# Cross-attention followed by a capacity-routed mixture of feed-forward experts

A Trainium2 kernel in raw Bass, and a series of changes to it. Each change is traced through the code, then its result is given.

The kernel runs attention, routing and experts in turn, with every engine's program written by hand and ordered by semaphore counts. Attention is a software pipeline over blocks: slot t runs four groups per block, while `behind` lets later stages work on earlier groups, and PSUM banks such as `bk_a`, `bk_b` and `bk_x` are handed from the tensor engine to the scalar and vector engines and back. Most operands are split into a float16 high part, copied by one engine, and a low part, the difference, so that a product is three matmuls. The experts phase loops over rounds of 16 blocks and over pairs of experts, gathering the next round's rows through one-hot matmuls while the current round's projections run. Each buffer or bank is reused after waits whose counts show, directly or through other engines' waits, that its readers have finished.

## The inputs

The reference program's inputs, by name, type and shape:

~~~text
x: float32 [64, 128, 128]
ctx_1024: float32 [64, 120, 128]
fside_1x1xSxS2_0: float32 [1, 1, 128, 120]
L0_xattn_Wq: float32 [1024, 128]
L0_xattn_Wk: float32 [1024, 128]
L0_xattn_Wv: float32 [1024, 128]
L0_xattn_Wp: float32 [128, 1024]
L0_ffn_gate_w: float32 [8, 128]
L0_ffn_w_gate: float32 [8, 512, 128]
L0_ffn_w_up: float32 [8, 512, 128]
L0_ffn_w_down: float32 [8, 128, 512]
~~~

## The kernel

This version passes the check below. Parts that the changes do not touch are left out, as marked.

~~~python
from contextlib import ExitStack
import concourse.bass as bass
from concourse import mybir
ALU = mybir.AluOpType
ACT = mybir.ActivationFunctionType
AX = mybir.AxisListType.X
F32 = mybir.dt.float32
F16 = mybir.dt.float16
U32 = mybir.dt.uint32
EPS = 1e-5
WSCALE = 16.0
FRONT = 5
DRAIN = 3
def cross_attention_moe_kernel(nc, x, ctx_t, bias, wqkv_t, wp_t, gate_t, ffn_w, out):
    S, B, D = x.shape
    K = ctx_t.shape[2]
    HD = wqkv_t.shape[1] // 3
    PAIRS = wp_t.shape[1]
    H = 2 * PAIRS
    DH = HD // H
    GROUPS = 4
    GH = H // GROUPS
    GP = PAIRS // GROUPS
    E = gate_t.shape[1]
    I = ffn_w.shape[1] // (3 * E)
    CAP = S // E * 2
    WCH = ffn_w.shape[1] // B
    SCORE = float(D) ** -0.5 / (WSCALE * WSCALE)
    assert S == 128 and D == 128 and DH == 64 and B % 16 == 0 and CAP == 32
    QK = GP * (S + K)
    OW = DH + 1
    with ExitStack() as ctx:
        def sb(name, shape, dt):
            return ctx.enter_context(nc.sbuf_tensor(name, shape, dt))
        def sem(name):
            return ctx.enter_context(nc.semaphore(name))
# ... lines 37 to 50 left out
def attention(nc, v):
    x, ctx_t, bias, wqkv_t, wp_t, gate_t, ffn_w = (v[n] for n in (
        "x", "ctx_t", "bias", "wqkv_t", "wp_t", "gate_t", "ffn_w"))
    S, B, D, K, HD, H, DH, E = (v[n] for n in ("S", "B", "D", "K", "HD", "H", "DH", "E"))
    PAIRS, GROUPS, GH, GP, WCH, SCORE, QK, OW = (v[n] for n in (
# ... lines 56 to 58 left out
    with ExitStack() as ctx:
        def sb(name, shape, dt):
            return ctx.enter_context(nc.sbuf_tensor(name, shape, dt))
        def two(name, shape, dt):
            return [sb(f"{name}{i}", shape, dt) for i in range(2)]
        def bank(name):
            return ctx.enter_context(nc.psum_tensor(name, [128, 512], F32))
# ... lines 66 to 123 left out
        def live(b):
            return not isinstance(b, int) or 0 <= b < B
        def upto(count):
            return min(count, B) if isinstance(count, int) else count
        def some(count):
            return not isinstance(count, int) or count > 0
        def alone(eng):
            eng.nop(nofuse=True)
        def slots(eng, slot, end=last, loop_end=loop_end, first=first):
            for t in range(first, FRONT):
                slot(t, t % 2)
            with eng.Fori(FRONT, loop_end - 1, 2) as t:
                slot(t, FRONT % 2)
                slot(t + 1, (FRONT + 1) % 2)
            for t in range(loop_end, end):
                slot(t, t % 2)
        def behind(t, g, k):
            return t - 1 + (g - k) // GROUPS, (g - k) % GROUPS
# ... lines 142 to 144 left out
            def slot(t, par):
                if some(t * 48):
                    sp.wait_ge(loaded, t * 48)
                sp.dma_start(x_sb[:, t, :], x[:, t, :]).then_inc(loaded, 16)
                if some(t - 1):
                    sp.wait_ge(ctx_ready, t - 1)
                sp.dma_start(ctx_f[par][:, :], ctx_t[:, t, :]).then_inc(loaded, 16)
                if some(t - 1):
                    sp.wait_ge(ffnw_ready, t - 1)
                src = ffn_w[:, bass.ds(t * WCH, WCH)] if not isinstance(t, int) else ffn_w[:, t * WCH:(t + 1) * WCH]
                sp.dma_start(wst[par][:, :], src).then_inc(loaded, 16)
            slots(sp, slot, end=B, first=0)
        @block.gpsimd
        def _(pool):
# ... lines 159 to 162 left out
            for i in range(2):
                pool.memset(v_hi[i][:, :, DH:OW], 1.0).then_inc(const_ready, 1)
            pool.wait_ge(pool_chain, 1)
            pool.affine_select(out=ident[:, :], in_=ident[:, :], compare_op=ALU.not_equal, fill=1.0,
# ... lines 167 to 170 left out
            def split(src, hi, lo, done):
                pool.tensor_copy(hi, src).then_inc(pool_chain, 1)
                return lambda: pool.tensor_tensor(lo, src, hi, ALU.subtract).then_inc(done, 1)
            def slot(t, par):
                c = chain(t)
# ... lines 176 to 184 left out
                if live(t + 1):
                    pool.wait_ge(loaded, (t + 2) * 48)
                    if some(4 * t):
                        pool.wait_ge(v_written, 4 * t)
                    i = (par + 1) % 2
                    alone(pool)
                    pool.tensor_copy(ctx_hi[i][:, :], ctx_f[i][:, :]).then_inc(pool_chain, 1)
                    pool.wait_ge(pool_chain, c[1])
                    pool.tensor_tensor(ctx_lo[i][:, :], ctx_f[i][:, :], ctx_hi[i][:, :],
                                       ALU.subtract).then_inc(ctx_ready, 1)
                if live(t):
                    if some(t):
# ... lines 197 to 203 left out
                    pool.wait_ge(pool_chain, c[3])
                    pool.tensor_tensor(ffn_lo[:, at], wsc[:, :], ffn_hi[:, at], ALU.subtract).then_inc(ffnw_ready, 1)
                if live(t - 3):
                    pool.wait_ge(xn2_ready, t - 2)
# ... lines 208 to 210 left out
                    pool.tensor_tensor(xg_lo[:, t - 3, :], xn2[:, :], xg_hi[:, t - 3, :],
                                       ALU.subtract).then_inc(xg_ready, 1)
            def chain(t):
                def before(t, lag, each):
                    return each * (t - lag) if not isinstance(t, int) else each * min(max(t - lag, 0), B)
                c = 1 + before(t, -1, 1) if not isinstance(t, int) else 1 + (t + 1)
                c = c + before(t, -1, 1) + before(t, 0, 2) + before(t, 3, 1)
                out = [c + 1]
                for part, k in ((t + 1, 1), (t, 2), (t - 3, 1)):
                    for _ in range(k):
                        out.append(out[-1] + (1 if live(part) else 0))
                return out
            slots(pool, slot)
        @block.scalar
        def _(act):
            act.dma_start(w_f[:, :], wqkv_t).then_inc(loaded_w, 16)
            act.dma_start(bias_sb[:, :], bias).then_inc(loaded_b, 16)
            act.dma_start(wp_sb[:, :, :], wp_t).then_inc(loaded_b, 16)
            act.dma_start(gate_sb[:, :], gate_t).then_inc(loaded_b, 16)
            act.wait_ge(loaded_w, 16)
            nc.scalar.activation(w_hi[:, :], w_f[:, :], ACT.Copy, scale=WSCALE).then_inc(w_hi_ready, 1)
            def step(t, par, g):
                n = 4 * (t - 1) + g
                b1, g1 = behind(t, g, 1)
                if live(b1):
                    act.wait_ge(pT_written, 4 * b1 + g1 + 1)
                    if some(4 * b1 + g1 - 1):
                        act.wait_ge(pv_written, 4 * b1 + g1 - 1)
                    nc.scalar.copy(pT_hi[g1 % 2][0:K, :, :].rearrange("p a b -> p (a b)"),
                                   bk_t[0:K, :]).then_inc(pT_hi_ready, 1)
                if live(t - 1):
                    act.wait_ge(neg_ready, n + 1)
                    if some(n - 1):
                        act.wait_ge(pT_written, n - 1)
                    for i in range(GH):
                        e = nc.scalar.activation(probs[g % 2][:, i, :], neg[g % 2][:, i, :], ACT.Exp,
                                                 bias=negmax[g % 2][:, i:i + 1], scale=-1.0)
                    e.then_inc(probs_ready, 1)
                if live(t):
                    act.wait_ge(qk_written, 4 * t + g + 1)
                    if some(4 * (t - 2) + g + 1):
                        act.wait_ge(scores_written, 4 * (t - 2) + g + 1)
                    nc.scalar.copy(qk_hi[par][:, g, :], bk_a[:, 0:QK]).then_inc(qk_hi_ready, 1)
                if g == GROUPS - 1 and live(t - 3):
                    act.wait_ge(logits_written, t - 2)
                    if live(t):
                        act.wait_ge(v_written, 4 * t + g + 1)
                    nc.scalar.copy(logits[:, t - 3, :], bk_b[:, 256:256 + E]).then_inc(logits_ready, 1)
                if live(t):
                    act.wait_ge(v_written, 4 * t + g + 1)
                    if some(4 * (t - 2) + g + 1):
                        act.wait_ge(pv_written, 4 * (t - 2) + g + 1)
                    nc.scalar.copy(v_hi[par][0:K, GH * g:GH * (g + 1), 0:DH],
                                   bk_b[0:K, 0:GH * DH].rearrange("p (a b) -> p a b", a=GH)).then_inc(v_hi_ready, 1)
                b3, g3 = behind(t, g, 3)
                if g == 2:
                    if live(t + 1):
                        act.wait_ge(xT_written, t + 2)
                    if live(t - 3):
                        act.wait_ge(x2T_written, t - 2)
                if live(b3):
                    act.wait_ge(oT_written, 4 * b3 + g3 + 1)
                    if some(4 * b3 + g3 - 1):
                        act.wait_ge(proj_written, 4 * b3 + g3 - 1)
                    nc.scalar.copy(oT[g3 % 2][:, :, :].rearrange("p a b -> p (a b)"),
                                   bk_x[:, 0:GP * S]).then_inc(oT_ready, 1)
                if g == 2 and live(t - 3):
                    if some(t - 3):
                        act.wait_ge(logits_written, t - 3)
                    nc.scalar.copy(x2T[:, :], bk_x[:, 384:512]).then_inc(x2T_ready, 1)
                if g == 2 and live(t + 1):
                    if some(4 * t):
                        act.wait_ge(qk_written, 4 * t)
                    nc.scalar.copy(xT_hi[(par + 1) % 2][:, :], bk_x[:, 256:384]).then_inc(xT_hi_ready, 1)
            slots(act, lambda t, par: [step(t, par, g) for g in range(GROUPS)])
        @block.vector
        def _(dve):
            dve.wait_ge(loaded_b, 48)
            nc.vector.tensor_scalar(bias_sb[:, :], bias_sb[:, :], 1.0 / SCORE, None,
                                    ALU.mult).then_inc(bias_ready, 1)
            dve.wait_ge(w_hi_ready, 1)
            nc.vector.scalar_tensor_tensor(out=w_lo[:, :], in0=w_f[:, :], scalar=WSCALE, in1=w_hi[:, :],
                                           op0=ALU.mult, op1=ALU.subtract).then_inc(w_ready, 1)
            dve.wait_ge(bias_ready, 1)
            dve.wait_ge(const_ready, 7)
            def chain(t):
                if not isinstance(t, int):
                    return (t + 1) + (t - 3) + 4 * (t - 1) - 2
                part = lambda lag: min(max(t - lag, 0), B)
                return part(-1) + part(3) + max(min(4 * (t - 1) - 2, 4 * B), 0)
            def step(t, par, g, c):
                n = 4 * (t - 1) + g
                if live(t - 1):
                    dve.wait_ge(scores_written, n + 1)
                    if some(n - 1):
                        dve.wait_ge(probs_ready, n - 1)
                    alone(dve)
                    for i in range(GH):
                        r = nc.vector.tensor_tensor_reduce(
                            out=neg[g % 2][:, i, :], in0=bk_s[i % 2][:, (i // 2) * K:(i // 2 + 1) * K],
                            in1=bias_sb[:, :], scale=-SCORE, scalar=3.0e38, op0=ALU.add, op1=ALU.min,
                            accum_out=negmax[g % 2][:, i:i + 1])
                    r.then_inc(neg_ready, 1)
                if g == 0 and live(t - 3):
                    dve.wait_ge(proj_written, 4 * (t - 3) + 4)
                    nc.vector.tensor_tensor(x_sb[:, t - 3, :], x_sb[:, t - 3, :], bk_y[:, 0:D],
                                            ALU.add).then_inc(x1_ready, 1)
                    dve.wait_ge(x1_ready, t - 2)
                    alone(dve)
                    nc.vector.bn_stats(stats[:, 1, :], x_sb[:, t - 3, :]).then_inc(dve_chain, 1)
                    c = c + 1
                if g == 0 and live(t + 1):
                    dve.wait_ge(loaded, (t + 2) * 48)
                    alone(dve)
                    nc.vector.bn_stats(stats[:, 0, :], x_sb[:, t + 1, :]).then_inc(dve_chain, 1)
                    c = c + 1
                if g == 0:
                    if some(c):
                        dve.wait_ge(dve_chain, c)
                    if some(t + 1):
                        dve.wait_ge(rstd_ready, t + 1)
                    parts = [k for k, b in ((0, t + 1), (1, t - 3)) if live(b)]
                    alone(dve)
                    for k in parts:
                        a = nc.vector.bn_aggr(mv[:, k, :], stats[:, k, :])
                    a.then_inc(stats_ready, 1)
                b1, g1 = behind(t, g, 1)
                if live(b1):
                    dve.wait_ge(pT_hi_ready, 4 * b1 + g1 + 1)
                    if some(4 * b1 + g1 - 1):
                        dve.wait_ge(pv_written, 4 * b1 + g1 - 1)
                    nc.vector.tensor_tensor(pT_lo[g1 % 2][0:K, :, :].rearrange("p a b -> p (a b)"), bk_t[0:K, :],
                                            pT_hi[g1 % 2][0:K, :, :].rearrange("p a b -> p (a b)"),
                                            ALU.subtract).then_inc(pT_lo_ready, 1)
                b2, g2 = behind(t, g, 2)
                if live(b2):
                    dve.wait_ge(pv_written, 4 * b2 + g2 + 1)
                    o = bk_o[:, 0:GH * OW].rearrange("p (a b) -> p a b", a=GH)
                    nc.vector.reciprocal(rsum[:, :], o[:, :, DH]).then_inc(dve_chain, 1)
                    c = c + 1
                    if some(c):
                        dve.wait_ge(dve_chain, c)
                    if some(4 * b2 + g2 - 1):
                        dve.wait_ge(oT_written, 4 * b2 + g2 - 1)
                    nc.vector.scalar_tensor_tensor(
                        out=o_sb[g2 % 2][:, :, :], in0=o[:, :, 0:DH], scalar=1.0 / WSCALE,
                        in1=rsum[:, :].rearrange("p (a b) -> p a b", b=1).to_broadcast([S, GH, DH]),
                        op0=ALU.mult, op1=ALU.mult).then_inc(o_ready, 1)
                if live(t):
                    dve.wait_ge(qk_hi_ready, 4 * t + g + 1)
                    if some(4 * (t - 2) + g + 1):
                        dve.wait_ge(scores_written, 4 * (t - 2) + g + 1)
                    nc.vector.tensor_tensor(qk_lo[par][:, g, :], bk_a[:, 0:QK], qk_hi[par][:, g, :],
                                            ALU.subtract).then_inc(qk_lo_ready, 1)
                    dve.wait_ge(v_hi_ready, 4 * t + g + 1)
                    if some(4 * (t - 2) + g + 1):
                        dve.wait_ge(pv_written, 4 * (t - 2) + g + 1)
                    nc.vector.tensor_tensor(v_lo[par][0:K, GH * g:GH * (g + 1), :],
                                            bk_b[0:K, 0:GH * DH].rearrange("p (a b) -> p a b", a=GH),
                                            v_hi[par][0:K, GH * g:GH * (g + 1), 0:DH],
                                            ALU.subtract).then_inc(v_lo_ready, 1)
                if g == 1:
                    dve.wait_ge(rstd_ready, t + 2)
                    if live(t + 1):
                        dve.wait_ge(xT_written, t + 1)
                        nc.vector.tensor_scalar(xn[:, :], x_sb[:, t + 1, :], mv[:, 0, 0:1], rstd[:, 0:1],
                                                ALU.subtract, ALU.mult).then_inc(xn_ready, 1)
                    if live(t - 3):
                        if some(t - 3):
# ... lines 380 to 382 left out
                        nc.vector.tensor_scalar(xn2[:, :], x_sb[:, t - 3, :], mv[:, 1, 0:1], rstd[:, 1:2],
                                                ALU.subtract, ALU.mult).then_inc(xn2_ready, 1)
                if g == 2 and live(t + 1):
                    dve.wait_ge(xT_hi_ready, t + 2)
                    if some(4 * t):
                        dve.wait_ge(qk_written, 4 * t)
                    i = (par + 1) % 2
                    nc.vector.tensor_tensor(xT_lo[i][:, :], bk_x[:, 256:384], xT_hi[i][:, :],
                                            ALU.subtract).then_inc(xT_lo_ready, 1)
                return c
            def slot(t, par):
                c = chain(t)
                for g in range(GROUPS):
                    c = step(t, par, g, c)
            slots(dve, slot)
        @block.tensor
        def _(pe):
            pe.wait_ge(const_ready, 7)
            pe.wait_ge(loaded_b, 48)
            def product(out, lhs, rhs, **kw):
                (lh, ll), (rh, rl) = lhs, rhs
                nc.tensor.matmul(out, lh, rh, start=True, stop=False)
                nc.tensor.matmul(out, ll, rh, start=False, stop=False)
                return nc.tensor.matmul(out, lh, rl, start=False, stop=True)
            def step(t, par, g):
                n = 4 * (t - 1) + g
                if live(t - 1):
                    p1 = (par + 1) % 2
                    pe.wait_ge(qk_lo_ready, n + 1)
                    if some(n):
                        pe.wait_ge(neg_ready, n)
                    for j in range(GP):
                        for lo_q, lo_k in ((0, 0), (1, 0), (0, 1)):
                            for h in range(2):
# ... lines 417 to 419 left out
                                m = nc.tensor.matmul(bk_s[h][:, j * K:(j + 1) * K], q, k,
                                                     start=lo_q + lo_k == 0, stop=lo_k == 1)
                    m.then_inc(scores_written, 1)
                b1, g1 = behind(t, g, 1)
                if live(b1):
# ... lines 425 to 431 left out
                if live(b2):
                    p2 = (par + 1) % 2 if g >= 2 else par
                    pe.wait_ge(pT_lo_ready, 4 * b2 + g2 + 1)
                    pe.wait_ge(v_lo_ready, 4 * b2 + g2 + 1)
                    if some(4 * b2 + g2):
                        pe.wait_ge(o_ready, 4 * b2 + g2)
                    for i in range(GH):
# ... lines 439 to 442 left out
                        m = nc.tensor.matmul(bk_o[:, i * OW:(i + 1) * OW], pl, v_hi[p2][0:K, h, :], start=False, stop=True)
                    m.then_inc(pv_written, 1)
                if live(t):
                    if g == 0:
                        if some(1):
                            pe.wait_ge(w_ready, 1)
                        pe.wait_ge(xT_lo_ready, t + 1)
                        pe.wait_ge(ctx_ready, t + 1)
                    if some(4 * t + g):
                        pe.wait_ge(qk_lo_ready, 4 * t + g)
                    xT = xT_hi[par][:, :], xT_lo[par][:, :]
                    cT = ctx_hi[par][:, :], ctx_lo[par][:, :]
                    for j in range(GP):
                        for base, at, wide, r in ((0, j * S, S, xT), (HD, GP * S + j * K, K, cT)):
                            c = base + 2 * DH * (GP * g + j)
                            w = w_hi[:, c:c + 2 * DH], w_lo[:, c:c + 2 * DH]
                            m = product(bk_a[:, at:at + wide], w, r)
                    m.then_inc(qk_written, 1)
                if g == 0:
                    if some(upto(t - 3)):
                        pe.wait_ge(logits_ready, upto(t - 3))
                if live(t):
                    if some(4 * t + g):
                        pe.wait_ge(v_lo_ready, 4 * t + g)
                if g == GROUPS - 1 and live(t - 3):
                    pe.wait_ge(x2T_ready, t - 2)
                    nc.tensor.matmul(bk_b[:, 256:256 + E], x2T[:, :], gate_sb[:, :],
                                     start=True, stop=True).then_inc(logits_written, 1)
                if live(t):
                    c = 2 * HD + GH * DH * g
                    product(bk_b[0:K, 0:GH * DH], cT, (w_hi[:, c:c + GH * DH], w_lo[:, c:c + GH * DH])
                            ).then_inc(v_written, 1)
                b3, g3 = behind(t, g, 3)
                if live(b3) or g == 2:
                    if some(4 * b3 + g3 if live(b3) else 0):
                        pe.wait_ge(oT_ready, 4 * b3 + g3 if live(b3) else 0)
                    if g == 3:
                        if some(t + 2 if live(t + 1) else 0):
                            pe.wait_ge(xT_lo_ready, t + 2 if live(t + 1) else 0)
                        if some(t - 2 if live(t - 3) else 0):
                            pe.wait_ge(x2T_ready, t - 2 if live(t - 3) else 0)
                    if g == 2:
                        if some(t + 1 if live(t) else 0):
                            pe.wait_ge(xT_lo_ready, t + 1 if live(t) else 0)
                        if some(t - 3 if live(t - 3) else 0):
                            pe.wait_ge(x2T_ready, t - 3 if live(t - 3) else 0)
                        if live(t + 1):
                            pe.wait_ge(xn_ready, t + 2)
                            nc.tensor.transpose(bk_x[:, 256:384], xn[:, :], ident[:, :]).then_inc(xT_written, 1)
                        if live(t - 3):
                            pe.wait_ge(xn2_ready, t - 2)
                            nc.tensor.transpose(bk_x[:, 384:512], xn2[:, :], ident[:, :]).then_inc(x2T_written, 1)
                if live(b3):
                    pe.wait_ge(o_ready, 4 * b3 + g3 + 1)
                    for j in range(GP):
                        m = nc.tensor.transpose(bk_x[:, j * S:(j + 1) * S],
                                                o_sb[g3 % 2][:, 2 * j:2 * j + 2, :].rearrange("p a b -> p (a b)"),
                                                ident[:, :])
                    m.then_inc(oT_written, 1)
                b4, g4 = behind(t, g, 4)
                if live(b4):
                    pe.wait_ge(oT_ready, 4 * b4 + g4 + 1)
                    if g4 == 0:
                        if some(b4):
                            pe.wait_ge(x1_ready, b4)
                    for j in range(GP):
                        m = nc.tensor.matmul(bk_y[:, 0:D], oT[g4 % 2][:, j, :], wp_sb[:, GP * g4 + j, :],
                                             start=(g4 == 0 and j == 0), stop=(g4 == GROUPS - 1 and j == GP - 1))
                    m.then_inc(proj_written, 1)
            slots(pe, lambda t, par: [step(t, par, g) for g in range(GROUPS)])
def routing(nc, v):
    S, B, E, CAP, WSCALE_ = v["S"], v["B"], v["E"], v["CAP"], WSCALE
    logits, ident, pick, gain, sem = (v[n] for n in ("logits", "ident", "pick", "gain", "sem"))
    R = B // 16
    with ExitStack() as ctx:
        def sb(name, shape, dt):
            return ctx.enter_context(nc.sbuf_tensor(name, shape, dt))
# ... lines 520 to 530 left out
        bk_aff = ctx.enter_context(nc.psum_tensor("bk_aff", [128, R, S], F32))
# ... lines 532 to 536 left out
        def _(act):
            act.wait_ge(shifted_ready, 1)
            nc.scalar.activation(weights[:, :, :], shifted[:, :, :], ACT.Exp).then_inc(exp_ready, 1)
        @block.tensor
        def _(pe):
            pe.wait_ge(aff_ready, 1)
            for r in range(R):
                m = nc.tensor.transpose(bk_aff[:, r, :], aff[:, r, :, :, :].rearrange("p a b c -> p (a b c)"),
                                        ident[:, :])
            m.then_inc(aff_written, 1)
        @block.vector
        def _(dve):
            count = [0]
            def done(instruction):
                count[0] += 1
                instruction.then_inc(chain, 1)
                dve.wait_ge(chain, count[0])
            def over_experts(a):
                return a.rearrange("p (a b) -> p a b", b=1).to_broadcast([S, B, E])
            done(nc.vector.tensor_reduce(top[:, :], logits[:, :, :], AX, ALU.max))
            nc.vector.tensor_tensor(shifted[:, :, :], logits[:, :, :], over_experts(top[:, :]),
                                    ALU.subtract).then_inc(shifted_ready, 1)
            dve.wait_ge(exp_ready, 1)
            done(nc.vector.tensor_reduce(total[:, :], weights[:, :, :], AX, ALU.add))
# ... lines 561 to 587 left out
def experts(nc, v):
    S, B, D, E, I, CAP = (v[n] for n in ("S", "B", "D", "E", "I", "CAP"))
    x_sb, xg_hi, xg_lo, ffn_hi, ffn_lo, ident, iota, pick, gain, out, sem = (v[n] for n in (
        "x_sb", "xg_hi", "xg_lo", "ffn_hi", "ffn_lo", "ident", "iota", "pick", "gain", "out", "sem"))
    R = B // 16
    M = 4
    T = M * 4 * CAP
    IC = I // 128
    UP, DOWN = E * I, 2 * E * I
    with ExitStack() as ctx:
        def sb(name, shape, dt):
            return ctx.enter_context(nc.sbuf_tensor(name, shape, dt))
        def two(name, shape, dt):
            return [sb(f"{name}{i}", shape, dt) for i in range(2)]
        def bank(name, dt=F32):
            return ctx.enter_context(nc.psum_tensor(name, [128, 2048 // mybir.dt.size(dt)], dt))
# ... lines 604 to 626 left out
        def some(count):
            return not isinstance(count, int) or count > 0
        def each_quad(eng, quad):
            quad(0)
            with eng.Fori(1, M, 1) as m:
                quad(m)
        def rounds(eng, step, combine):
            def one(r, gather, scatter):
                for e in range(2):
                    step(r, e, e, gather)
                    if scatter and e == 0:
                        combine(r - 1)
                with eng.Fori(2, E - 1, 2) as e:
                    step(r, e, 0, gather)
                    step(r, e + 1, 1, gather)
# ... lines 642 to 645 left out
            if R > 1:
                one(R - 1, False, True)
        def quad_of(e, odd):
            if isinstance(e, int):
                return e // 2
            return (e - odd) // 2
        block = ctx.enter_context(nc.Block())
        @block.sync
        def _(sp):
            for r in range(R):
                sp.wait_ge(out_ready, M * (r + 1))
                sp.dma_start(out[:, 16 * r:16 * (r + 1), :], x_sb[:, 16 * r:16 * (r + 1), :]).then_inc(stored, 16)
            sp.wait_ge(stored, 16 * R)
        @block.tensor
        def _(pe):
            pe.wait_ge(ident_ready, 1)
            bk_h16 = bk_h[:, :].bitcast(F16)
            def scattered(r1, e):
                if not (isinstance(e, int) and e == 0):
                    if some(M * (r1 - 1)):
                        pe.wait_ge(out_ready, M * (r1 - 1))
            def turn(r1, m, e):
                a = 4 * r1 + m
                pe.wait_ge(hot_t_ready, a + 1)
                if some(a):
                    pe.wait_ge(hot_ready, a)
                scattered(r1, e)
                for e in range(E):
                    t = nc.tensor.transpose(bk_h16[:, e * 128:(e + 1) * 128], hot_t[:, e, :], ident_h[:, :])
                t.then_inc(hot_written, 1)
            def gather(r1, m, q, e):
                a = 4 * (4 * r1 + m) + q
                pe.wait_ge(hot_ready, 4 * r1 + m + 1)
                if some(a):
                    pe.wait_ge(x_in_ready, a)
                scattered(r1, e)
                rhs = hot[:, :, q * CAP:(q + 1) * CAP]
                b = 16 * r1 + 4 * m + q
                nc.tensor.matmul(bk_x[:, 0:E * CAP], xg_hi[:, b, :], rhs, start=True, stop=True)
                nc.tensor.matmul(bk_x[:, E * CAP:2 * E * CAP], xg_lo[:, b, :], rhs,
                                 start=True, stop=True).then_inc(gather_written, 1)
            def quad(m):
                turn(0, m, 0)
                for q in range(4):
                    gather(0, m, q, 0)
            def projections(r, e, n, ic):
                k = IC * n + ic
                if ic == 0:
                    pe.wait_ge(x_in_ready, 16 * (r + 1))
                par = r % 2
                for bk, written, free, base in ((bk_g, gate_written, silu_ready, 0), (bk_u, up_written, hid_f_ready, UP)):
                    if some(k - 1):
                        pe.wait_ge(free, k - 1)
                    at = bass.ds(base + e * I + ic * 128, 128)
                    o = bk[ic % 2][:, :]
                    hi, lo = x_in[:, par, 0, e, :], x_in[:, par, 1, e, :]
                    nc.tensor.matmul(o, ffn_hi[:, at], hi, start=True, stop=False)
                    nc.tensor.matmul(o, ffn_lo[:, at], hi, start=False, stop=False)
                    nc.tensor.matmul(o, ffn_hi[:, at], lo, start=False, stop=True).then_inc(written, 1)
            def down(n, e, par):
                pe.wait_ge(hid_lo_ready, IC * (n + 1))
                if some(n):
                    pe.wait_ge(y_f_ready, n)
                for m in range(M):
                    for ic in range(IC):
                        at = bass.ds(DOWN + e * I + ic * D, D)
                        o = bk_y[:, m * D:(m + 1) * D]
                        hh, hl = (hid[i][par][:, ic, m * 128:(m + 1) * 128] for i in range(2))
                        nc.tensor.matmul(o, hh, ffn_hi[:, at], start=ic == 0, stop=False)
                        nc.tensor.matmul(o, hl, ffn_hi[:, at], start=False, stop=False)
                        t = nc.tensor.matmul(o, hh, ffn_lo[:, at], start=False, stop=ic == IC - 1)
                t.then_inc(down_written, 1)
            def step(r, e, odd, with_gather):
                n = E * r + e
                m = quad_of(e, odd)
                projections(r, e, n, 0)
                if with_gather and odd:
                    gather(r + 1, m, 1, e)
                projections(r, e, n, 1)
                if with_gather:
                    gather(r + 1, m, 2, e) if odd else turn(r + 1, m, e)
                if not (isinstance(n, int) and n == 0):
                    before = e - 1 if not isinstance(e, int) or e > 0 else E - 1
                    if isinstance(e, int) and e == 1 or not isinstance(e, int):
                        if some(M * r):
                            pe.wait_ge(out_ready, M * r)
                    down(n - 1, before, 1 - odd)
                if with_gather:
                    gather(r + 1, m, 3 if odd else 0, e)
                projections(r, e, n, 2)
                projections(r, e, n, 3)
            def combine(r):
                pe.wait_ge(y_lo_ready, E * (r + 1))
                pe.wait_ge(y_f_ready, E * (r + 1))
                if not isinstance(r, int) or r < R - 1:
                    if not isinstance(r, int) or r + 2 < R:
                        pe.wait_ge(x_in_ready, 16 * (r + 2) + 1)
                        pe.wait_ge(hot_ready, 4 * (r + 2) + 1)
                    else:
                        pe.wait_ge(x_in_ready, 16 * R)
                        pe.wait_ge(hot_ready, 4 * R)
                pe.wait_ge(back_ready, M * (r + 1))
                for m in range(M):
                    for e in range(E):
                        for i in range(2):
                            for q in range(4):
                                rows = slice(32 * q, 32 * (q + 1))
                                t = nc.tensor.matmul(bk_q[q][:, m * D:(m + 1) * D], back[rows, m, e, :],
                                                     y[i][rows, e, m, :], start=e + i == 0,
                                                     stop=(e == E - 1 and i == 1))
                t.then_inc(scatter_written, 1)
            each_quad(pe, quad)
# ... lines 758 to 761 left out
        def _(act):
            def x_in_part(r1, m, q):
                a = 4 * (4 * r1 + m) + q
                act.wait_ge(gather_written, a + 1)
                if some(IC * E * (r1 - 1)):
                    act.wait_ge(up_written, IC * E * (r1 - 1))
                for i in range(2):
                    c = nc.scalar.copy(x_in[:, r1 % 2, i, :, bass.ds(m * 128 + q * CAP, CAP)],
                                       bk_x[:, i * E * CAP:(i + 1) * E * CAP].rearrange("p (a b) -> p a b", a=E))
                c.then_inc(x_in_ready, 1)
            def quad(m):
                for q in range(4):
                    x_in_part(0, m, q)
            def gate(n, ic):
                k = IC * n + ic
                act.wait_ge(gate_written, k + 1)
                if some(k - 1):
                    act.wait_ge(hid_f_ready, k - 1)
                nc.scalar.activation(silu[ic % 2][:, :], bk_g[ic % 2][:, :], ACT.Silu,
                                     scale=1.0 / WSCALE).then_inc(silu_ready, 1)
            def hid_hi(n, ic, par):
                k = IC * n + ic
                act.wait_ge(hid_f_ready, k + 1)
                nc.scalar.copy(hid[0][par][:, ic, :], hid_f[ic % 2][:, :]).then_inc(hid_hi_ready, 1)
            def y_hi(n, e):
                act.wait_ge(y_f_ready, n + 1)
                nc.scalar.copy(y[0][:, e, :, :].rearrange("p a b -> p (a b)"), y_f[:, :]).then_inc(y_hi_ready, 1)
            def step(r, e, odd, with_gather):
                n = E * r + e
                m = quad_of(e, odd)
                first = isinstance(n, int) and n == 0
                gate(n, 0)
                if not first:
                    hid_hi(n - 1, IC - 1, 1 - odd)
                if with_gather and odd:
                    x_in_part(r + 1, m, 1)
                gate(n, 1)
                hid_hi(n, 0, odd)
                if with_gather:
                    for q in (2, 3) if odd else (0,):
                        x_in_part(r + 1, m, q)
                gate(n, 2)
                hid_hi(n, 1, odd)
                if not first:
                    if isinstance(e, int) and e == 1 or not isinstance(e, int):
                        if some(r):
                            act.wait_ge(scatter_written, r)
                    y_hi(n - 1, e - 1 if not isinstance(e, int) or e > 0 else E - 1)
                gate(n, 3)
                hid_hi(n, 2, odd)
            each_quad(act, quad)
            rounds(act, step, lambda r: None)
            hid_hi(E * R - 1, IC - 1, 1)
            y_hi(E * R - 1, E - 1)
        @block.gpsimd
        def _(pool):
            pool.tensor_copy(ident_h[:, :], ident[:, :]).then_inc(ident_ready, 1)
            def hid_lo(n, ic, par):
                k = IC * n + ic
                pool.wait_ge(hid_hi_ready, k + 1)
                nc.gpsimd.tensor_tensor(hid[1][par][:, ic, :], hid_f[ic % 2][:, :], hid[0][par][:, ic, :],
                                        ALU.subtract).then_inc(hid_lo_ready, 1)
            def y_lo(n, e):
                pool.wait_ge(y_hi_ready, n + 1)
                part = [y[i][:, e, :, :].rearrange("p a b -> p (a b)") for i in range(2)]
                nc.gpsimd.tensor_tensor(part[1], y_f[:, :], part[0], ALU.subtract).then_inc(y_lo_ready, 1)
            def step(r, e, odd, with_gather):
                n = E * r + e
                first = isinstance(n, int) and n == 0
                if not first:
                    hid_lo(n - 1, IC - 1, 1 - odd)
                for ic in range(2):
                    hid_lo(n, ic, odd)
                if not first:
                    y_lo(n - 1, e - 1 if not isinstance(e, int) or e > 0 else E - 1)
                hid_lo(n, 2, odd)
            rounds(pool, step, lambda r: None)
            hid_lo(E * R - 1, IC - 1, 1)
            y_lo(E * R - 1, E - 1)
        @block.vector
        def _(dve):
            iota_e = iota[:, :].rearrange("p (a b) -> p a b", a=1).to_broadcast([128, E, S])
            def one_hot(dst, quad):
                return nc.vector.tensor_tensor(
                    dst, iota_e,
                    pick[:, quad, :].rearrange("p (a b) -> p a b", b=1).to_broadcast([128, E, S]), ALU.is_equal)
            def hot_rows(r1, m):
                a = 4 * r1 + m
                if some(a):
                    dve.wait_ge(hot_written, a)
                one_hot(hot_t[:, :, :], a).then_inc(hot_t_ready, 1)
            def hot_columns(r1, m):
                a = 4 * r1 + m
                dve.wait_ge(hot_written, a + 1)
                if some(4 * a):
                    dve.wait_ge(gather_written, 4 * a)
                nc.vector.tensor_copy(hot[:, :, :].rearrange("p a b -> p (a b)"),
                                      bk_h[:, :].bitcast(F16)).then_inc(hot_ready, 1)
            def quad(m):
                hot_rows(0, m)
                hot_columns(0, m)
            def hidden(n, ic):
                k = IC * n + ic
                dve.wait_ge(silu_ready, k + 1)
                dve.wait_ge(up_written, k + 1)
                if some(k - 1):
                    dve.wait_ge(hid_lo_ready, k - 1)
                nc.vector.tensor_tensor(hid_f[ic % 2][:, :], bk_u[ic % 2][:, :], silu[ic % 2][:, :],
                                        ALU.mult).then_inc(hid_f_ready, 1)
            def gated(n, r, e):
                dve.wait_ge(down_written, n + 1)
                if some(n):
                    dve.wait_ge(y_lo_ready, n)
                nc.vector.tensor_tensor(
                    y_f[:, :].rearrange("p (a b) -> p a b", a=M), bk_y[:, :].rearrange("p (a b) -> p a b", a=M),
                    gain[:, bass.ds(M * r, M), e].rearrange("p (a b) -> p a b", b=1).to_broadcast([128, M, D]),
                    ALU.mult).then_inc(y_f_ready, 1)
            def step(r, e, odd, with_gather):
                n = E * r + e
                m = quad_of(e, odd)
                if with_gather and not odd:
                    hot_rows(r + 1, m)
                hidden(n, 0)
                hidden(n, 1)
                if with_gather and not odd:
                    hot_columns(r + 1, m)
                if not (isinstance(n, int) and n == 0):
                    if isinstance(e, int) and e == 0:
                        gated(n - 1, r - 1, E - 1)
                    else:
                        gated(n - 1, r, e - 1)
                hidden(n, 2)
                if odd:
                    if some(r):
                        dve.wait_ge(scatter_written, r)
                    one_hot(back[:, m, :, :], M * r + m).then_inc(back_ready, 1)
                hidden(n, 3)
            def combine(r):
                dve.wait_ge(scatter_written, r + 1)
                for q in range(4):
                    at = x_sb[:, bass.ds(16 * r, 16), :].rearrange("p (a b) d -> p a b d", b=4)[:, :, q, :]
                    nc.vector.scalar_tensor_tensor(
                        out=at, in0=bk_q[q][:, :].rearrange("p (a b) -> p a b", a=M), scalar=1.0 / WSCALE,
                        in1=at, op0=ALU.mult, op1=ALU.add).then_inc(out_ready, 1)
# ... lines 906 to 909 left out
def kernel(x, ctx_1024, fside_1x1xSxS2_0, L0_xattn_Wq, L0_xattn_Wk, L0_xattn_Wv, L0_xattn_Wp,
# ... lines 911 to 934 left out
    args = [nc.dram_tensor(name, a.shape, mybir.dt.from_np(a.dtype), kind="ExternalInput").ap()
            for name, a in arrays.items()]
    out = nc.dram_tensor("out", arrays["x"].shape, F32, kind="ExternalOutput").ap()
# ... lines 938 to 941 left out
~~~

## The check

Each version is built for the chip and then run in the instruction-level simulator with its race detector on. The run must end, and the outputs must be finite and agree with the reference within bounds. A version can fail by a data race (a PSUM bank conflict among them), a semaphore race, a deadlock, NaN or inf, wrong values, a read of memory that it has not written, or a refusal by the build. The simulator fills memory that was never written with NaN and refuses most reads of bytes that still belong to an earlier tile.

## Change 1, to the kernel above

~~~diff
--- before.py
+++ after.py
@@ -300,6 +300,20 @@
                 return part(-1) + part(3) + max(min(4 * (t - 1) - 2, 4 * B), 0)
             def step(t, par, g, c):
                 n = 4 * (t - 1) + g
+                tw, gw, pw = (t, g - 1, par) if g else (t - 1, GROUPS - 1, (par + 1) % 2)
+                if live(tw):
+                    dve.wait_ge(qk_hi_ready, 4 * tw + gw + 1)
+                    if some(4 * (tw - 2) + gw + 1):
+                        dve.wait_ge(scores_written, 4 * (tw - 2) + gw + 1)
+                    nc.vector.tensor_tensor(qk_lo[pw][:, gw, :], bk_a[:, 0:QK], qk_hi[pw][:, gw, :],
+                                            ALU.subtract).then_inc(qk_lo_ready, 1)
+                if gw == 2 and live(tw + 1):
+                    dve.wait_ge(xT_hi_ready, tw + 2)
+                    if some(4 * tw):
+                        dve.wait_ge(qk_written, 4 * tw)
+                    i = (pw + 1) % 2
+                    nc.vector.tensor_tensor(xT_lo[i][:, :], bk_x[:, 256:384], xT_hi[i][:, :],
+                                            ALU.subtract).then_inc(xT_lo_ready, 1)
                 if live(t - 1):
                     dve.wait_ge(scores_written, n + 1)
                     if some(n - 1):
@@ -474,18 +488,18 @@
                             ).then_inc(v_written, 1)
                 b3, g3 = behind(t, g, 3)
                 if live(b3) or g == 2:
-                    if some(4 * b3 + g3 if live(b3) else 0):
-                        pe.wait_ge(oT_ready, 4 * b3 + g3 if live(b3) else 0)
+                    if live(b3) and some(4 * b3 + g3):
+                        pe.wait_ge(oT_ready, 4 * b3 + g3)
                     if g == 3:
-                        if some(t + 2 if live(t + 1) else 0):
-                            pe.wait_ge(xT_lo_ready, t + 2 if live(t + 1) else 0)
-                        if some(t - 2 if live(t - 3) else 0):
-                            pe.wait_ge(x2T_ready, t - 2 if live(t - 3) else 0)
+                        if live(t + 1) and some(t + 2):
+                            pe.wait_ge(xT_lo_ready, t + 2)
+                        if live(t - 3) and some(t - 2):
+                            pe.wait_ge(x2T_ready, t - 2)
                     if g == 2:
-                        if some(t + 1 if live(t) else 0):
-                            pe.wait_ge(xT_lo_ready, t + 1 if live(t) else 0)
-                        if some(t - 3 if live(t - 3) else 0):
-                            pe.wait_ge(x2T_ready, t - 3 if live(t - 3) else 0)
+                        if live(t) and some(t + 1):
+                            pe.wait_ge(xT_lo_ready, t + 1)
+                        if live(t - 3) and some(t - 3):
+                            pe.wait_ge(x2T_ready, t - 3)
                         if live(t + 1):
                             pe.wait_ge(xn_ready, t + 2)
                             nc.tensor.transpose(bk_x[:, 256:384], xn[:, :], ident[:, :]).then_inc(xT_written, 1)
~~~

The vector engine's `step` gains, at its head, the `qk_lo` and `xT_lo` subtractions for the previous group, with their increments, the existing ones staying in place, and the tensor engine's wait guards are rewritten. Two things are to be checked: whether each count awaited on `qk_lo_ready` marks the group it names as split out of `bk_a`, and whether each count awaited on `xT_lo_ready` marks its `xT_lo` as written.

`qk_lo_ready` is raised by the existing subtraction of a group and again at the head of the next step. Group 0 alone brings it to 2, which is what `pe.wait_ge(qk_lo_ready, 4 * t + g)` asks before group 2 overwrites `bk_a`, with group 1 still to be split. That count is a fault, but group 0 starts only in slot t = 0.

Block 0's `xT_lo` is written earlier, in slot t = -1, where `live(t + 1)` holds and `live(t)` does not. The step with g = 2 ends with the existing subtraction, behind `xT_hi_ready` 1. The next step opens with the added one: `tw` is -1 and `gw` is 2, so it waits for the same 1, and `(pw + 1) % 2` selects the same buffer.

No wait on `xT_lo_ready` stands between them, and the Trainium skill ("VectorE: DVE Perf Modes") says the flush between vector instructions is no data-visibility fence. The two writes are unordered. They carry equal values, harmless alone on a chip; the surplus increment is not.

Verdict: it fails with a data race.

Result: the version failed with a data race.

~~~text
RaceCondition: Single-core race (core 0)
WRITE(xT_lo0) without proper synchronization with prior op WRITE(xT_lo0) which is DVE instruction #6, but this WRITE is only synchronized with DVE instructions through #5.
Prior Instruction I-1195 : DVE TensorTensor wait:S[xT_hi_ready]>=1 out=[dt.float16@xT_lo0_set:[[128, 128], [1, 128]]] in=[dt.float32@bk_x_set+256:[[512, 128], [1, 128]], dt.float16@xT_hi0_set:[[128, 128], [1, 128]]] op=AluOpType.subtract  update:S[xT_lo_ready]++1
Current Instruction I-1197 : DVE TensorTensor wait:S[xT_hi_ready]>=1 out=[dt.float16@xT_lo0_set:[[128, 128], [1, 128]]] in=[dt.float32@bk_x_set+256:[[512, 128], [1, 128]], dt.float16@xT_hi0_set:[[128, 128], [1, 128]]] op=AluOpType.subtract  update:S[xT_lo_ready]++1
~~~

## Change 2, to the kernel above

This one passes the check and is taken as given; later changes start from it.

~~~diff
--- before.py
+++ after.py
@@ -474,18 +474,18 @@
                             ).then_inc(v_written, 1)
                 b3, g3 = behind(t, g, 3)
                 if live(b3) or g == 2:
-                    if some(4 * b3 + g3 if live(b3) else 0):
-                        pe.wait_ge(oT_ready, 4 * b3 + g3 if live(b3) else 0)
+                    if live(b3) and some(4 * b3 + g3):
+                        pe.wait_ge(oT_ready, 4 * b3 + g3)
                     if g == 3:
-                        if some(t + 2 if live(t + 1) else 0):
-                            pe.wait_ge(xT_lo_ready, t + 2 if live(t + 1) else 0)
-                        if some(t - 2 if live(t - 3) else 0):
-                            pe.wait_ge(x2T_ready, t - 2 if live(t - 3) else 0)
+                        if live(t + 1) and some(t + 2):
+                            pe.wait_ge(xT_lo_ready, t + 2)
+                        if live(t - 3) and some(t - 2):
+                            pe.wait_ge(x2T_ready, t - 2)
                     if g == 2:
-                        if some(t + 1 if live(t) else 0):
-                            pe.wait_ge(xT_lo_ready, t + 1 if live(t) else 0)
-                        if some(t - 3 if live(t - 3) else 0):
-                            pe.wait_ge(x2T_ready, t - 3 if live(t - 3) else 0)
+                        if live(t) and some(t + 1):
+                            pe.wait_ge(xT_lo_ready, t + 1)
+                        if live(t - 3) and some(t - 3):
+                            pe.wait_ge(x2T_ready, t - 3)
                         if live(t + 1):
                             pe.wait_ge(xn_ready, t + 2)
                             nc.tensor.transpose(bk_x[:, 256:384], xn[:, :], ident[:, :]).then_inc(xT_written, 1)
~~~

## Change 3, on top of change 2

~~~diff
--- before.py
+++ after.py
@@ -722,8 +722,8 @@
                 if with_gather and odd:
                     gather(r + 1, m, 1, e)
                 projections(r, e, n, 1)
-                if with_gather:
-                    gather(r + 1, m, 2, e) if odd else turn(r + 1, m, e)
+                if with_gather and odd:
+                    gather(r + 1, m, 2, e)
                 if not (isinstance(n, int) and n == 0):
                     before = e - 1 if not isinstance(e, int) or e > 0 else E - 1
                     if isinstance(e, int) and e == 1 or not isinstance(e, int):
@@ -731,8 +731,10 @@
                             pe.wait_ge(out_ready, M * r)
                     down(n - 1, before, 1 - odd)
                 if with_gather:
-                    gather(r + 1, m, 3 if odd else 0, e)
+                    gather(r + 1, m, 3, e) if odd else turn(r + 1, m, e)
                 projections(r, e, n, 2)
+                if with_gather and not odd:
+                    gather(r + 1, m, 0, e)
                 projections(r, e, n, 3)
             def combine(r):
                 pe.wait_ge(y_lo_ready, E * (r + 1))
~~~

In even steps with a gather, the tensor engine now issues `turn` after `down` and `gather` for quarter 0 after `projections(r, e, n, 2)`. Two things are to be checked: whether `down` can complete while the vector engine waits on `hot_written` in `hot_columns` ahead of `gated`, and whether `projections(r, e, n, 2)` can complete while the scalar engine waits on `gather_written` in `x_in_part` ahead of `gate(n, 2)`.

In an even step `hot_columns` waits for `hot_written` from `turn`, which now stands behind `down(n - 1, before, 1 - odd)`. With `IC` 4, `down` waits for `hid_lo_ready` 4n and `y_f_ready` n - 1. The first count ends with `hidden(n - 1, 3)`, then its `hid_hi` behind `gate(n, 0)`, then the GpSimd step's first `hid_lo`; the second comes from `gated` for n - 2. The vector engine issues its share in step n - 1, ahead of `hot_columns`, so `down`, `turn`, `hot_columns` and `gated` follow in a line.

`projections(r, e, n, 2)` waits for `silu_ready` and `hid_f_ready` 4n + 1, given by `gate(n, 0)` and `hidden(n, 0)`, which precede `x_in_part` and `hot_columns`. Quarter 0's `gather` then needs `hot_ready` from `hot_columns` and an `x_in_ready` count of earlier quarters only; its increment frees `x_in_part` and `gate(n, 2)`.

Both moved calls stay inside their step. `combine(r - 1)` follows step 0 of round r, which still supplies `x_in_ready` 16(r + 1) + 1 and `hot_ready` 4(r + 1) + 1.

Verdict: it passes the check.

Result: the version passed the check.

## Change 4, on top of change 2

~~~diff
--- before.py
+++ after.py
@@ -300,6 +300,13 @@
                 return part(-1) + part(3) + max(min(4 * (t - 1) - 2, 4 * B), 0)
             def step(t, par, g, c):
                 n = 4 * (t - 1) + g
+                tw, gw, pw = (t, g - 1, par) if g else (t - 1, GROUPS - 1, (par + 1) % 2)
+                if live(tw):
+                    dve.wait_ge(qk_hi_ready, 4 * tw + gw + 1)
+                    if some(4 * (tw - 2) + gw + 1):
+                        dve.wait_ge(scores_written, 4 * (tw - 2) + gw + 1)
+                    nc.vector.tensor_tensor(qk_lo[pw][:, gw, :], bk_a[:, 0:QK], qk_hi[pw][:, gw, :],
+                                            ALU.subtract).then_inc(qk_lo_ready, 1)
                 if live(t - 1):
                     dve.wait_ge(scores_written, n + 1)
                     if some(n - 1):
@@ -334,6 +341,14 @@
                     for k in parts:
                         a = nc.vector.bn_aggr(mv[:, k, :], stats[:, k, :])
                     a.then_inc(stats_ready, 1)
+                if live(tw):
+                    dve.wait_ge(v_hi_ready, 4 * tw + gw + 1)
+                    if some(4 * (tw - 2) + gw + 1):
+                        dve.wait_ge(pv_written, 4 * (tw - 2) + gw + 1)
+                    nc.vector.tensor_tensor(v_lo[pw][0:K, GH * gw:GH * (gw + 1), :],
+                                            bk_b[0:K, 0:GH * DH].rearrange("p (a b) -> p a b", a=GH),
+                                            v_hi[pw][0:K, GH * gw:GH * (gw + 1), 0:DH],
+                                            ALU.subtract).then_inc(v_lo_ready, 1)
                 b1, g1 = behind(t, g, 1)
                 if live(b1):
                     dve.wait_ge(pT_hi_ready, 4 * b1 + g1 + 1)
~~~

The vector engine's `step` gains the previous group's `qk_lo` subtraction at its head and the `v_lo` one after `bn_aggr`, each with its increment, the existing subtractions staying in place. Two things are to be checked: whether `bk_a` and `bk_b` still hold that group at the added reads, and whether counts awaited on `qk_lo_ready` and `v_lo_ready` mark the groups they name as split.

The tensor engine writes group 1 into `bk_a` and `bk_b` behind `pe.wait_ge(qk_lo_ready, 4 * t + g)` and `pe.wait_ge(v_lo_ready, 4 * t + g)`, both 1 in slot t = 0. The existing subtractions of group 0 supply that 1, and neither wait covers the added reads. The banks need not hold group 0 then.

Each group raises both semaphores twice, so group 2's waits for 2 are met by group 0 alone. Whether these two faults give wrong values depends on the tensor engine's progress; that the pair of writes below is unordered does not.

In the step with g = 0 the existing subtraction waits for `qk_hi_ready` 1 and writes `qk_lo[par][:, g, :]`. Only the `v_lo` subtraction, behind `v_hi_ready` 1, separates it from the next step's head, where `tw` and `gw` are 0. The added subtraction waits for `qk_hi_ready` 1 and writes the same slice. Neither count follows from the first write, and issue order alone on the vector engine is no data-visibility fence. The writes race, and on a chip the second can store a difference taken from group 1.

Verdict: it fails with a data race.

Result: the version failed with a data race.

~~~text
RaceCondition: Single-core race (core 0)
WRITE(qk_lo0) without proper synchronization with prior op WRITE(qk_lo0) which is DVE instruction #9, but this WRITE is only synchronized with DVE instructions through #7.
Prior Instruction I-1204 : DVE TensorTensor wait:S[qk_hi_ready]>=1 out=[dt.float16@qk_lo0_set:[[1984, 128], [1, 496]]] in=[dt.float32@bk_a_set:[[512, 128], [1, 496]], dt.float16@qk_hi0_set:[[1984, 128], [1, 496]]] op=AluOpType.subtract  update:S[qk_lo_ready]++1
Current Instruction I-1208 : DVE TensorTensor wait:S[qk_hi_ready]>=1 out=[dt.float16@qk_lo0_set:[[1984, 128], [1, 496]]] in=[dt.float32@bk_a_set:[[512, 128], [1, 496]], dt.float16@qk_hi0_set:[[1984, 128], [1, 496]]] op=AluOpType.subtract  update:S[qk_lo_ready]++1
~~~

## Change 5, on top of change 2

~~~diff
--- before.py
+++ after.py
@@ -797,9 +797,9 @@
                     x_in_part(r + 1, m, 1)
                 gate(n, 1)
                 hid_hi(n, 0, odd)
-                if with_gather:
-                    for q in (2, 3) if odd else (0,):
-                        x_in_part(r + 1, m, q)
+                if with_gather and odd:
+                    x_in_part(r + 1, m, 2)
+                    x_in_part(r + 1, m, 3)
                 gate(n, 2)
                 hid_hi(n, 1, odd)
                 if not first:
@@ -807,6 +807,8 @@
                         if some(r):
                             act.wait_ge(scatter_written, r)
                     y_hi(n - 1, e - 1 if not isinstance(e, int) or e > 0 else E - 1)
+                if with_gather and not odd:
+                    x_in_part(r + 1, m, 0)
                 gate(n, 3)
                 hid_hi(n, 2, odd)
             each_quad(act, quad)
~~~

In even steps with a gather, the scalar engine now runs `x_in_part(r + 1, m, 0)` after `y_hi` instead of before `gate(n, 2)`. Two things are to be checked: whether the waits of `gate(n, 2)`, `hid_hi(n, 1, odd)` and `y_hi` can be met before that `x_in_ready` increment, and whether `bk_x` keeps the gathered quarter until the copy, including against `combine`.

In an even step the tensor engine issues `turn`, `down`, quarter 0's `gather`, then `projections(r, e, n, 2)`. That `gather` waits for an `x_in_ready` count of earlier quarters only, so the `gate_written` count 4n + 3 for `gate(n, 2)` arrives without the moved copy. `hid_hi(n, 1, odd)` needs `hidden(n, 1)`, issued ahead of `hot_columns`. `y_hi` needs `y_f_ready` n from `gated`, which follows `hot_columns` and needs `down_written` n; `turn` and `down` both precede the `gather`. Its `scatter_written` wait starts at e = 1, after `combine(r - 1)`.

`bk_x` is rewritten by `gather` behind `pe.wait_ge(x_in_ready, a)`. Quarter 1 has an `a` one larger than quarter 0, so it waits for the moved copy's increment.

`combine(r - 1)` runs after step 0 of round r and, while a further round is gathered, waits for `x_in_ready` 16(r + 1) + 1, which is exactly that step's moved copy. At e = 0 `y_hi` has no `scatter_written` wait, so the copy needs nothing from `combine`. The order closes without a circle.

Verdict: it passes the check.

Result: the version passed the check.
